# A change to a kernel

A Trainium2 kernel in Tile. Each change is traced through the code before it is run; then its result is given, and at the end why.

## The inputs

From the reference program:

~~~python
kernel_name = 'mk_metaformer_d2_conv_nchw256_4e482f'
~~~

The reference program's inputs, by name, type and shape:

~~~text
x: float32 [4, 256, 64, 64]
L0_conv_w_off: float32 [27, 256, 3, 3]
L0_conv_b_off: float32 [27]
L0_conv_w_conv: float32 [256, 256, 3, 3]
L0_ffn_U_i: float32 [256, 256]
L0_ffn_V_i: float32 [256, 256]
L0_ffn_b_i: float32 [256]
L0_ffn_U_f: float32 [256, 256]
L0_ffn_V_f: float32 [256, 256]
L0_ffn_b_f: float32 [256]
L0_ffn_U_c: float32 [256, 256]
L0_ffn_V_c: float32 [256, 256]
L0_ffn_b_c: float32 [256]
L0_ffn_U_o: float32 [256, 256]
L0_ffn_V_o: float32 [256, 256]
L0_ffn_b_o: float32 [256]
L1_conv_w: float32 [256, 3]
L1_conv_gamma: float32 [256]
L1_conv_beta: float32 [256]
L1_conv_running_mean: float32 [256]
L1_conv_running_var: float32 [256]
L1_ffn_U_i: float32 [256, 256]
L1_ffn_V_i: float32 [256, 256]
L1_ffn_b_i: float32 [256]
L1_ffn_U_f: float32 [256, 256]
L1_ffn_V_f: float32 [256, 256]
L1_ffn_b_f: float32 [256]
L1_ffn_U_c: float32 [256, 256]
L1_ffn_V_c: float32 [256, 256]
L1_ffn_b_c: float32 [256]
L1_ffn_U_o: float32 [256, 256]
L1_ffn_V_o: float32 [256, 256]
L1_ffn_b_o: float32 [256]
~~~

## The kernel

This version passes the check below. Parts that the changes do not touch are left out, as marked.

~~~python
from contextlib import ExitStack
import numpy as np
import concourse.bass as bass
import concourse.tile as tile
from concourse import bass_isa, mybir
from concourse._compat import with_exitstack
from concourse.bass import ds
from concourse.masks import make_identity
F32 = mybir.dt.float32
I32 = mybir.dt.int32
BF16 = mybir.dt.bfloat16
AF = mybir.ActivationFunctionType
# ... lines 13 to 16 left out
P = 128
B, C, H, W = 4, 256, 64, 64
T = H * W
NC = C // P
K = 9
NOM = 27
R = H // 2
NTILE = 2 * W
BLOCK = 3 * NOM
OC = 8
NB = 8
RING = 40
TX, TY = W + 1, H + 2
NENT = TX * TY
WARM = 16
FIRST = 4
# ... lines 33 to 43 left out
def norm_of(nc, pool, st, eps, width=None):
# ... lines 45 to 60 left out
def prepare(tc, pools, const, wts_, x_in, table, errands):
    after = pools["after"]
    nc = Ordered(tc.nc, after)
    ident, from_above, from_below = const
    woff, bias, grid = wts_
    vp, ps_tr, ps_ac, ps_ms, ps_a, ps_b, sm, cm_p, yp = (
        pools[n] for n in ("v", "tr", "acc", "misc", "ga", "gb", "small", "cm", "y")
# ... lines 68 to 91 left out
    def taps(zp, b0, nb, c, xt, first, last):
        lo, hi = max(c - 1, b0), min(c + 2, b0 + nb)
        for e in range(2):
            for k in range(NC):
                nc.tensor.matmul(
# ... lines 97 to 101 left out
                    skip_group_check=True,
                )
    def offsets(p, z):
        o, half = divmod(p, OC)
        if half == 0:
            om[o] = ps_tr.tile([P, 2, OC, NOM], F32, name="om", tag="tr")
        for e in range(2):
            for ky in range(3):
                nc.tensor.matmul(
# ... lines 111 to 115 left out
                    skip_group_check=True,
# ... lines 117 to 160 left out
    N = len(groups)
    blocks = [(max(c - 1, 0), min(c + n + 1, W)) for c, n in groups]
# ... lines 163 to 179 left out
    sts, norms = {}, {}
# ... lines 181 to 185 left out
            st = sm.tile([P, 20, 6], F32, name="st", tag="sth")
            sts[gs[-1]] = st, []
        st, of = sts[gs[-1]]
# ... lines 189 to 200 left out
    def to_table(g):
        c, n = groups[g]
        lo, hi = int(g == 0), n + more[g]
        for e, engine in enumerate((nc.sync if g < N - 3 else nc.gpsimd, nc.gpsimd)):
# ... lines 205 to 208 left out
            elif at[g] == 1:
                last = groups[g - 1][1] + more[g - 1]
# ... lines 211 to 213 left out
            for i in range(B):
                rows = tabs[i, :, 1 + e : 1 + H : 2].rearrange("x y c -> y x c")
                own = columns(e, g, lo - 1, hi)[i * R : (i + 1) * R]
                both = bass.AP(own.tensor, own.offset, [own.ap[0], [C, hi - lo], [1, 2 * C]])
                engine.dma_start(rows[:, c + lo : c + hi], both)
    kept = {}
    def summed(g, zp):
# ... lines 221 to 224 left out
        known = [(blocks[g - 1], kept.pop(g - 1))] if g else []
        if g == N - 1:
            known.append(((split - 2, split), early))
        for (lo, hi), x in known:
# ... lines 229 to 278 left out
    banks = {}
    for g, (c, n) in enumerate(groups):
        ps = (ps_ac, ps_ac) if g % 2 == 0 else (ps_a, ps_b)
        tags = ("acc", "acc") if g % 2 == 0 else ("ga", "gb")
        banks[g] = [p.tile([P, 6 * BLOCK], F32, name=f"z{t}", tag=t) for p, t in zip(ps, tags)]
        b0, b1 = blocks[g]
        for j in range(n):
# ... lines 286 to 290 left out
            taps(banks[g], b0, b1 - b0, c + j, now, j == 0, j == n - 1)
            if j == 0:
                if g:
                    summed(g - 1, banks.pop(g - 1))
                stats(g + 3)
            if j == 1 and g > 1:
                offsets(blocks[g - 1][0], kept[g - 1])
        if g + 1 < N:
            to_table(g + 1)
        while there < N and old[there] <= g - 2:
# ... lines 301 to 304 left out
        if g > 2 and errands:
            errands.pop(0)(nc.sync)
        for o in [*om] if g > 1 and blocks[g - 1][0] % OC else []:
            samples(o, om.pop(o))
    summed(N - 1, banks.pop(N - 1))
    offsets(blocks[N - 1][0], kept[N - 1])
    for o in [*om]:
        samples(o, om.pop(o))
    assert not errands
    return plan
class InOrder:
    def __init__(self, tc):
        self.tc, self.last = tc, {}
    def __call__(self, ins):
        i = ins.ins
        if i.engine in self.last:
            self.tc.add_manual_dep(
                i,
                self.last[i.engine],
# ... lines 324 to 326 left out
        self.last[i.engine] = i.name
# ... lines 328 to 344 left out
def lstm_weights(nc, pool, U, V, bias, tag="", errands=None, space=None):
    do = (lambda fetch: fetch(nc.sync)) if errands is None else errands.append
    if space is None:
        Us = pool.tile([P, NC, 3, C], F32, name=f"Us{tag}")
        Vs = pool.tile([P, NC, 3, C], F32, name=f"Vs{tag}")
    else:
        Us, Vs = (
            space[:, i * NC * 3 * C : (i + 1) * NC * 3 * C].rearrange("p (k g c) -> p k g c", k=NC, g=3)
            for i in range(2)
        )
    bs = pool.tile([P, 3, NC], F32, name=f"bs{tag}")
    for g in range(3):
        for w, a in ((Us, U), (Vs, V)):
            do(lambda queue, g=g, w=w, a=a: queue.dma_start(w[:, :, g, :], a[g].rearrange("(k p) m -> p k m", p=P)))
        def fetch(queue, g=g):
            with nc.allow_non_contiguous_dma(reason="256 numbers"):
                queue.dma_start(bs[:, g, :], bias[g].rearrange("(m p) -> p m", p=P))
        do(fetch)
    return Us, Vs, bs
GATES = (2, 0, 1)
SHARED = ((2, 0), (1,))
def project(nc, G, Us, x, shared=SHARED):
    for gs in shared:
        for g in gs:
            for m in range(NC):
                for k in range(NC):
                    nc.tensor.matmul(
                        G[g][:, m],
# ... lines 373 to 376 left out
                        skip_group_check=True,
                    )
def project_two(nc, G, Us, x, half):
    todo = [(g, m, k) for g in GATES for m in range(NC) for k in range(NC)]
    for g, m, k in todo[half * len(todo) // 2 : (half + 1) * len(todo) // 2]:
        out = G[g][:, m]
        if len(x.shape) > 4:
            out = out.rearrange("p n (b i) -> p n b i", i=x.shape[4])
        nc.tensor.matmul(
# ... lines 386 to 390 left out
            skip_group_check=True,
        )
def recur(nc, G, Vs, h, shared=SHARED):
    for gs in shared:
        for g in gs:
            for m in range(NC):
                for k in range(NC):
                    nc.tensor.matmul(
                        G[g][:, m],
                        Vs[:, k, g, m * P : (m + 1) * P],
# ... lines 401 to 403 left out
                        skip_group_check=True,
                    )
def update(nc, pool, shape, G, bs, h, cell, out):
    tg = pool.tile(shape, F32, name="tg", tag="tg")
    ti = pool.tile(shape, F32, name="ti", tag="ti")
    to = pool.tile(shape, F32, name="to", tag="to")
    hc = pool.tile(shape, F32, name="hc", tag="hc")
    th = pool.tile(shape, F32, name="th", tag="th")
    nc.vector.tensor_mul(hc, h, cell)
    for t, g, f in ((tg, 2, AF.Tanh), (ti, 0, AF.Sigmoid)):
        for m in range(NC):
            nc.scalar.activation(t[:, m], G[g][:, m], f, bias=bs[:, g, m : m + 1])
    nc.vector.tensor_mul(tg, tg, ti)
    nc.vector.tensor_add(cell, hc, tg)
    for m in range(NC):
# ... lines 419 to 424 stand in the diff
def shift(nc, to, guess):
    to, guess = segments(to), segments(guess)
    nc.vector.memset(to[:, :, :, 0:1], 0.0)
    nc.vector.tensor_copy(to[:, :, :, 1:R], guess[:, :, :, 0 : R - 1])
class Spare:
    def __init__(self):
        self.todo = {}
    def give(self, engine, slot, us, do, room=lambda: True, urgent=False, soon=False):
        left = self.todo.setdefault(engine, [])
        at = 0 if urgent else sum(t[4] for t in left) if soon else len(left)
        left.insert(at, (slot, us, do, room, urgent or soon))
    def run(self, engine, slot, us, late=6, more=0.0):
        left = self.todo.get(engine, [])
# ... lines 438 to 449 left out
def sample_and_recur(
    tc, pools, const, wconv, x_in, table, plan, x1, x2, weights, cnt, gate, fetches, errands
):
    nc = Ordered(tc.nc, pools["after"])
    ident = const[0]
    Us, Vs, bs = weights
    vp, ps_tr, ps_ac, ps_ms, ps_a, ps_b, sm, st, cm_p, yp = (
        pools[n] for n in ("v", "tr", "acc", "misc", "ga", "gb", "small", "state", "cm", "y")
    )
    ring, squares = pools["ring"], pools["squares"]
    SQUARES = squares.shape[1] // 4
    shape = [P, NC, P]
    spare = Spare()
    give = spare.give
    PAIRS = NTILE * K // 2
    START = 26 - 9 * FIRST // 2
    SAMPLED = range(FIRST, FIRST + NTILE)
    STEPS = len(ORDER)
# ... lines 468 to 472 left out
    def gather(n):
        r = rounds[n] = {"units": [], "sq": [], "w": [], "v": []}
        for i in range(2):
# ... lines 476 to 480 left out
            sq = squares[:, 4 * k : 4 * k + 4].rearrange("p n c -> p (n c)")
# ... lines 482 to 490 left out
    def scale(n):
        r = rounds[n]
        for i in range(2):
            v = vp.tile([P, C], F32, name="v", tag="v", bufs=6)
            nc.scalar.activation(v, r["sq"][i][:, 0:C], AF.Copy, scale=r["w"][i][0])
            r["v"].append(v)
    def combine(n):
        r = rounds[n]
        for q in range(1, 4):
            for v, sq, w in zip(r["v"], r["sq"], r["w"]):
                nc.vector.scalar_tensor_tensor(v, sq[:, q * C : (q + 1) * C], w[q], v, ALU.mult, ALU.add)
    def turn(n):
        r = rounds[n]
        r["tr"] = ps_tr.tile([P, 2, NC, P], F32, name="tr", tag="tr")
        for i in range(2):
            for k in range(NC):
                nc.tensor.transpose(r["tr"][:, i, k], r["v"][i][:, k * P : (k + 1) * P], ident)
    def copy(n):
        r = rounds[n]
        r["vt"] = vp.tile([P, 2, NC, P], F32, name="vt", tag="vt", bufs=3)
        nc.scalar.copy(r["vt"], r["tr"])
    acc = {}
    def convolve(n, slot):
        r = rounds.pop(n)
        for i, (q, kk) in enumerate(r["units"]):
# ... lines 516 to 518 left out
            for k in range(NC):
                nc.tensor.matmul(
                    acc[p][:, j],
                    r["vt"][:, i, k],
                    wconv[:, k, kk, :],
                    start=((j, kk, k) == (0, 0, 0)),
                    stop=(kk == K - 1 and k == NC - 1),
                    skip_group_check=True,
# ... lines 527 to 529 left out
    through = set(range(FIRST))
# ... lines 531 to 534 left out
    sts = {}
    def stat(b):
        if b not in sts:
            sts[b] = [
                sm.tile([P, 2 * NB], F32, name=n, tag=f"{n}b", bufs=4) for n in ("su", "nm", "ss")
            ]
        return sts[b]
    def plus(x, a, b, j):
        su = stat(b)[0]
        nc.vector.scalar_tensor_tensor(x, x, 1.0, a, ALU.mult, ALU.add, accum_out=su[:, j : j + 1])
    def spread(n, k, b, j, slot):
        su, nm, ss = stat(b)
        nc.scalar.activation(nm[:, j : j + k], su[:, j : j + k], AF.Copy, scale=-1.0 / C)
        for i in range(k):
            c = slice(j + i, j + i + 1)
            sq = sm.tile([P, C], F32, name="sq", tag="sqb", bufs=1)
            nc.scalar.activation(sq, place(n + i)[:, 0], AF.Square, bias=nm[:, c], accum_out=ss[:, c])
        left[b].update(range(j, j + k))
        if b < NTILE // NB - 3:
            parts = (0, 2, 4, 6, 2 * NB if b >= 4 else NB)
        elif b < NTILE // NB:
            parts = (0, 2, 4, 6, NB, 2 * NB)
        elif b == NTILE // NB:
            parts = (0, 2, FIRST, NB, NB + NB // 2, 2 * NB)
        elif b == NTILE // NB + 1:
            parts = (NB, NB + NB // 2, 2 * NB)
        else:
            parts = range(NB, 2 * NB + 1, {STEPS // NB + 1: 2, STEPS // NB: 4}.get(b, NB))
        for lo, hi in zip(parts, parts[1:]):
# ... lines 564 to 578 left out
    def norms(b, lo, hi, slot):
# ... lines 580 to 615 left out
        def last(slot):
# ... lines 617 to 671 left out
        cms[n] = cm_p.tile([P, 2, NC, P], F32, name="cm", tag="cm")
# ... lines 673 to 722 left out
        (y, _), (both, _) = result(n, slot), result(0, slot)
# ... lines 724 to 734 left out
    state = {}
    def begin():
        state["cell"] = st.tile(shape, F32, name="cell", tag="cell")
        state["cguess"] = st.tile(shape, F32, name="cguess", tag="cguess")
        state["hguess"] = st.tile(shape, F32, name="hguess", tag="hguess")
        state["h"] = st.tile(shape, F32, name="h", tag="h", bufs=3)
        state["hc"] = st.tile(shape, F32, name="hc", tag="hc")
# ... lines 742 to 744 left out
    G = {}
    def project_part(n, gs):
        cm = cms[n - n % 2][:, n % 2]
# ... lines 748 to 752 left out
        else:
            at, tag = (ps_tr, "tr") if other else (ps_b, "gb")
            G[n][gs[0]] = at.tile([P, NC, P], F32, name="gb", tag=tag)
# ... lines 756 to 759 left out
    def gates_of(n, gs):
        for g, f in gs:
            name = {2: "tg", 0: "ti", 1: "to"}[g]
            state[name] = st.tile(shape, F32, name=name, tag=name)
            for m in range(NC):
                nc.scalar.activation(state[name][:, m], G[n][g][:, m], f, bias=bs[:, g, m : m + 1])
    def added(n, slot):
        h = state.pop(("h", n))
        taken["ms"] += 1
        ht = ps_ms.tile([P, C], F32, name="ht", tag="ms")
        for k in range(NC):
            nc.tensor.transpose(ht[:, k * P : (k + 1) * P], h[:, k], ident)
        def add(slot):
            b, j = divmod(n, NB)
            plus(place(n)[:, 0], ht, b + 2, NB + j)
            taken["ms"] -= 1
            if n % 2:
                nc.sync.dma_start(x2[:, ORDER[n] - 1 : ORDER[n] + 1], place(n - 1, 2))
            if n >= LAST:
                spread(n, 1, b + 2, NB + j, slot)
            else:
                give("ACT", slot + 1, 0.9, lambda s: spread(n, 1, b + 2, NB + j, s))
        give("DVE", slot + 1, 0.48, add, urgent=n >= LAST)
    def core(s, engine):
        us = 0.0
        for n in sorted({max(0, (2 * (s - START - d)) // 9 + e) for d in range(5) for e in (0, 1)}):
# ... lines 786 to 803 left out
            if engine == "ACT":
# ... lines 805 to 807 left out
                if at == 2:
                    gates_of(n, ((1, AF.Sigmoid),))
                    state["th"] = st.tile(shape, F32, name="th", tag="th")
                    nc.scalar.activation(state["th"], state["c"], AF.Tanh)
                    us += 0.9
            if engine == "DVE":
                if at == 1:
                    nc.vector.tensor_mul(state["tg"], state["tg"], state["ti"])
                    nc.vector.tensor_add(state["c"], state["hc"], state["tg"])
                    us += 0.86
                if at == 2:
                    h = state["hguess"] if n == WARM - 1 else st.tile(shape, F32, name="h", tag="h", bufs=3)
                    nc.vector.tensor_mul(h, state["to"], state["th"])
                    if n >= WARM:
                        state["h", n] = h
                    if n == WARM - 1:
                        h = st.tile(shape, F32, name="h", tag="h", bufs=3)
                        shift(nc, h, state["hguess"])
                        shift(nc, state["cell"], state["cguess"])
                        state["c"] = state["cell"]
                    state["h"] = h
                    if n + 1 < STEPS:
                        state["hc"] = st.tile(shape, F32, name="hc", tag="hc")
                        nc.vector.tensor_mul(state["hc"], h, state["c"])
# ... lines 832 to 837 left out
    def fill(engine, s, us):
        if s < PAIRS + 4:
            spare.run(engine, s, BESIDE[engine] - us)
        elif s > step_slot(STEPS - 1) + 3:
            spare.run(engine, s, 9.0)
        else:
            n = max(n for n in range(STEPS) if step_slot(n) <= s)
            most = ALONE if s < step_slot(LAST) else END if s < step_slot(STEPS - 1) else LASTLY
            spare.run(engine, s, most[engine][s - step_slot(n)], 1000, 9.0 if s < PAIRS + 16 else 0.0)
# ... lines 847 to 849 left out
    for p in range(2):
        fetch(FIRST // 2 + p, nc.scalar)
    s = 0
    while s <= step_slot(STEPS) or not spare.empty():
        if s % 9 == 0 and s // 9 + 2 + FIRST // 2 <= STEPS // 2 - 1:
            p = s // 9 + 2 + FIRST // 2
            fetch(p)
            if 2 * p not in SAMPLED:
                b, q = divmod(2 * p, NB)
                give(
# ... lines 860 to 862 left out
                    lambda slot, b=b, q=q // 2: normed(b, q, *normal[b - NTILE // NB], slot),
                    room("xn", 2),
                )
        if s > PAIRS + 16 and errands:
            errands.pop(0)(nc.sync)
        if 0 <= s - 2 < PAIRS:
            copy(s - 2)
# ... lines 870 to 877 left out
        if fetches:
            fetches.pop(0)(nc.scalar)
# ... lines 880 to 891 left out
    held = ((state["cell"], state["cguess"]), (state["h"], state["hguess"]))
    apart = [differences(nc.gpsimd, st, i, pair) for i, pair in enumerate(held)]
    return early, lambda: count_held(nc, st, cnt, apart)
def differences(engine, st, i, pair):
    d = st.tile([P, NC, P], F32, name="dif", tag=("hc", "tg")[i])
# ... lines 897 to 899 left out
def count_held(nc, st, cnt, apart):
    for i, d in enumerate(apart):
        ok = st.tile([P, NC, P], F32, name="ok", tag="th")
        nc.vector.tensor_scalar(
# ... lines 904 to 907 left out
            ALU.is_le,
            ALU.add,
            accum_out=cnt[:, i : i + 1],
        )
def gated_lstm(tc, pools, const, weights, src, dst, cnt, gate):
    nc = Ordered(tc.nc, pools["after"])
    ident = const[0]
    Us, Vs, bs = weights
    rs_y, low_y, (pg, gb), early = gate
    st, cm_p, sm, ps_ms, yp, vp = (pools[n] for n in ("state", "cm", "small", "misc", "y", "v"))
    shape = [P, NC, P]
    ring = pools["ring"][:, 0 : 4 * NB].rearrange("p (b j) c -> p b j c", b=4)
    assert len(ORDER) % RING == 3 * NB and WARM == 2 * NB
    hx = pools["ring"][:, 4 * NB : 5 * NB]
    SQ = 32
    through_dram = {n: pools["dram"].tile([4, P, 2, C], F32, name=f"{n}d") for n in "xh"}
    N, NBATCH = len(ORDER), len(ORDER) // NB
    def load(b):
        if b < NBATCH:
            t0 = ORDER[b * NB]
            nc.sync.dma_start(ring[:, (b + 1) % 4], src[:, t0 : t0 + NB])
    def store(b, lo=0, hi=NB):
        t0 = ORDER[b * NB]
        nc.sync.dma_start(dst[:, t0 + lo : t0 + hi], ring[:, (b + 1) % 4, lo:hi])
    sts, normal, turned, cms, styles = {}, {}, {}, {}, {}
    def gated(b, j):
        if b >= NBATCH:
# ... lines 935 to 941 stand in the diff
        elif (b, j) in styles:
            d = styles.pop((b, j))
        else:
            d = yp.tile([P, C], F32, name="d", tag="y")
# ... lines 946 to 960 stand in the diff
                lo, _ = part(b, j)
                normalize(nc, xn[:, i], ring[:, (b + 1) % 4, j], *normal[b, lo], j - lo)
            turned[b, p] = xn
    def squares(out, x):
        nc.vector.transpose(
            out.rearrange("p (a k i) -> p a k i", k=NC, i=SQ), x.rearrange("p k (a i) -> p a k i", i=SQ)
        )
    def across(queue, name, slot, out, x):
        d = through_dram[name][slot % 4]
        queue.dma_start(d, x)
        to = d.rearrange("(b j) n (a q) -> a j n b q", b=P // SQ, a=P // SQ)
# ... lines 972 to 977 stand in the diff
            for i in range(2):
                squares(sq[:, i], xn[:, i].rearrange("p (k q) -> p k q", k=NC))
            cm = cm_p.tile([P, 2, C], F32, name="cm", tag="cm")
            across(nc.sync, "x", b * NB // 2 + p, cm, sq)
            cms[b, p] = cm.rearrange("p n (b k i) -> p n k b i", k=NC, i=SQ)
        elif b < NBATCH:
            xn = turned.pop((b, p))
            pt = ps_ms.tile([P, 2, NC, P], F32, name="xt", tag="ys")
            for i in range(2):
                for k in range(NC):
                    nc.tensor.transpose(pt[:, i, k], xn[:, i, k * P : (k + 1) * P], ident)
            turned[b, p] = pt
    def keep(b, p):
# ... lines 991 to 997 stand in the diff
        b, p = n // NB, n % NB // 2
        if half == 0:
            one = ("ga", "gb")[n // 2 % 2]
            banks[n] = {
# ... lines 1002 to 1007 stand in the diff
    def gates_at(n):
        return {g: bank[:, :, n % 2] for g, bank in banks[n - n % 2].items()}
    cell = st.tile(shape, F32, name="cell", tag="cell")
    cguess = st.tile(shape, F32, name="cguess", tag="cguess")
    hguess = st.tile(shape, F32, name="hguess", tag="hguess")
    hc = st.tile(shape, F32, name="hc", tag="hc")
    nc.gpsimd.memset(cguess, 0.0)
    nc.gpsimd.memset(hc, 0.0)
    for b in range(2, 4):
# ... lines 1017 to 1021 left out
    c, last = cguess, None
    for j in range(FIRST, FIRST + 4):
        gated(0, j)
    norms(0, FIRST)
    ready(0, FIRST // 2)
    norm(0, FIRST // 2 + 1)
    project_half(FIRST, 0)
    turn(0, FIRST // 2 + 1)
    project_half(FIRST, 1)
    keep(0, FIRST // 2 + 1)
    for j in range(NB // 2):
# ... lines 1033 to 1050 stand in the diff
        nc.vector.tensor_add(x, x, hx[:, j].rearrange("p (b k i) -> p k b i", k=NC, i=SQ))
        if j % 4 == 3:
            store(b, j - 3, j + 1)
        if j == NB - 1:
            load(b + 4)
    def tiles(b, lo, n):
        for j in range(lo, lo + n):
            gated(b, j)
    def style(b, lo, n):
        for j in range(lo, lo + n):
            d = styles[b, j] = early[ORDER[FIRST + (b * NB + j - FIRST) % (2 * NB - FIRST)]]
# ... lines 1062 to 1081 left out
    def spare(b, j):
        for which, *of in AT_FIRST.get(b * NB + j, ()):
            which(*of)
        if b < 2:
            return
        late = int(b == 2)
        if j == 0 and not late:
            norms(b + 1)
        if 1 + late <= j <= 4 + late:
            norm(b + 1, j - 1 - late)
        if 2 + late <= j <= 5 + late:
            turn(b + 1, j - 2 - late)
            keep(b + 1, j - 2 - late)
# ... lines 1095 to 1103 stand in the diff
        out = hguess if n == WARM - 1 else st.tile(shape, F32, name="h", tag="h", bufs=3)
        for t, g, f in ((tg, 2, AF.Tanh), (ti, 0, AF.Sigmoid), (to, 1, AF.Sigmoid)):
            for m in range(NC):
# ... lines 1107 to 1113 stand in the diff
            h = st.tile(shape, F32, name="h", tag="h", bufs=3)
            shift(nc, h, hguess)
            shift(nc, cell, cguess)
            c = cell
        if n + 1 < N:
# ... lines 1119 to 1124 stand in the diff
                store(last[0], 0, NB // 2)
        if len(adds) > 3 or adds and b == NBATCH - 1:
            add(*adds.pop(0))
        if j == NB - 1 and b < 2:
# ... lines 1129 to 1134 stand in the diff
    count_held(nc, st, cnt, [differences(nc.vector, st, i, x) for i, x in enumerate(((cell, cguess), (h, hguess)))])
class Gate:
    def __init__(self, tc, pools, const, params):
        self.tc, self.pools, self.const, self.params = tc, pools, const, params
        kp = pools["keep"]
        self.low = kp.tile([P, NTILE], F32, name="glow", tag="glow")
        self.rs = kp.tile([P, NTILE], F32, name="grs", tag="grs")
        self.mx = kp.tile([P, 2, C], F32, name="gmx", tag="gmx")
        self.lanes = kp.tile([P, 2, 2, C], F32, name="lanes", tag="lanes")
        self.pq = None
        self.own = kp.tile([P, B], F32, name="own", tag="own")
    def scaled(self, nc, gamma, rvar):
        nc.vector.tensor_scalar(rvar, rvar, 1e-5, None, ALU.add)
        ws, scale, rmean, beta = self.params
        nc.vector.tensor_mul(scale, gamma, inv_sqrt(nc, self.pools["small"], rvar, NC))
        for k in range(NC):
            nc.vector.tensor_scalar(ws[:, k], ws[:, k], scale[:, k : k + 1], None, ALU.mult)
        nc.vector.tensor_mul(rmean, rmean, scale)
        nc.vector.tensor_sub(beta, beta, rmean)
    def begin(self):
# ... lines 1155 to 1157 left out
        ident = self.const[0]
        nc.vector.tensor_reduce(self.own, ident.rearrange("p (i r) -> p i r", i=B), AX.X, ALU.add)
    def add(self, nc, x, tiles, sums):
        new = self.pq is None
        if new:
            self.pq = self.pools["misc"].tile([P, 2, NC, B], F32, name="pq", tag="ys")
        for q in sums:
            for k in range(NC):
                for i in tiles:
                    nc.tensor.matmul(
                        self.pq[:, q, k],
                        x[:, q, i, k * P : (k + 1) * P],
                        self.own,
                        start=(new and q + k + i == 0),
                        stop=(len(tiles) == 1 and q + k == 2),
                        skip_group_check=True,
                    )
    def gates(self, early, meanwhile):
        nc = Ordered(self.tc.nc, self.pools["after"])
        ident = self.const[0]
        sm, ps_ms, wk = (self.pools[n] for n in ("small", "misc", "median"))
        space = self.pools["squares"].rearrange("p n c -> p (n c)")
        ws, scale, rmean, beta = self.params
        NU = NC * 3
# ... lines 1182 to 1184 left out
        steps = wk.tile([P, B - 1, NU], BF16, name="steps", tag="steps")
        nc.gpsimd.memset(ones, 1.0)
        nc.gpsimd.memset(less, -1.0)
        for j in range(NU):
            nc.gpsimd.memset(steps[:, :, j : j + 1], float(j))
# ... lines 1190 to 1196 left out
        for k in range(NC):
            nc.tensor.transpose(pm[:, k], mx[:, k * P : (k + 1) * P], ident)
# ... lines 1199 to 1203 left out
        nc.vector.tensor_scalar(me, pq[:, 0].rearrange("p k i -> p i k"), 1.0 / T, None, ALU.mult)
        va = wk.tile([P, B * NC], F32, name="va", tag="va")
        va3 = va.rearrange("p (i k) -> p i k", i=B)
        nc.vector.scalar_tensor_tensor(va3, me, float(T), me, ALU.mult, ALU.mult)
        nc.vector.tensor_sub(va3, pq[:, 1].rearrange("p k i -> p i k"), va3)
        nc.vector.tensor_scalar(va, va, 1.0 / (T - 1.0), 1e-30, ALU.mult, ALU.max)
        r = inv_sqrt(nc, sm, va, B * NC)
        nc.vector.tensor_mul(u[:, :, :, 2], va3, r.rearrange("p (i k) -> p i k", i=B))
        uf = u.rearrange("p i k s -> p i (k s)")
        columns = u.rearrange("p i k s -> p (i k s)")
        ub = space[:, 0 : B * P * NU].rearrange("p (g n) -> p g n", n=4 * P)
        banks = [(at, self.pools[at]) for at in ("acc", "acc", "tr", "tr", "ga", "gb")]
        own = []
        for g, (tag, ps) in enumerate(banks):
            bank = ps.tile([P, 4 * P], F32, name=f"u{tag}", tag=tag)
            for n in range(4):
                c = 4 * g + n
                nc.tensor.transpose(
                    bank[:, n * P : (n + 1) * P], columns[:, c : c + 1].to_broadcast([P, P]), ident
                )
            if g == 1:
                nc.vector.tensor_copy(ub[:, g], bank)
# ... lines 1226 to 1232 stand in the diff
        net = wk.tile([P, NU], F32, name="net", tag="net")
        both = wk.tile([P, NU], F32, name="both", tag="both")
        cols = self.pools["ga"].tile([P, 4 * P], F32, name="cols", tag="ga")[:, 0 : IN_ROWS * NU]
        nc.tensor.matmul(cols, ones, steps, start=True, stop=False, skip_group_check=True)
        for i in range(IN_ROWS):
            each_ub = space[:, i * P * NU : (i + 1) * P * NU]
            for j in range(NU):
                cmp = self.pools["cm"].tile([P, 2, NC, P], F32, name="cmp", tag="cm")
                cmp = cmp.rearrange("p a k q -> p (a k q)").bitcast(BF16)[:, 0 : (NU - j) * P]
                nc.vector.tensor_scalar(
                    cmp, each_ub[:, j * P :], uf[:, i, j : j + 1], None, ALU.is_le, ALU.add, accum_out=le[:, i, j : j + 1]
                )
                for k in range(j + 1, NU):
                    at = i * NU + k
                    nc.tensor.matmul(
                        cols[:, at : at + 1],
                        cmp[:, (k - j) * P : (k - j + 1) * P],
                        less,
                        start=False,
# ... lines 1252 to 1262 stand in the diff
        nc.tensor.matmul(idle[:, 0, 0:2], ident, le[:, 0, 0:2], start=True, stop=True)
        def turn_over(n):
# ... lines 1265 to 1272 stand in the diff
            nc.vector.tensor_scalar(here[:, n], le, float(place), BIG, ALU.is_le, ALU.mult)
        nc.vector.scalar_tensor_tensor(
            here, here, -1.0, uf.unsqueeze(1).to_broadcast([P, 2, B, NU]), ALU.mult, ALU.subtract
        )
        nc.vector.tensor_reduce(pick, here, AX.X, ALU.max)
        mid = wk.tile([P, 2, B], F32, name="mid", tag="mid")
        nc.gpsimd.partition_all_reduce(
            mid.rearrange("p n i -> p (n i)"), pick.rearrange("p n i -> p (n i)"), P, bass_isa.ReduceOp.max
        )
        med = wk.tile([P, B], F32, name="med", tag="med")
        nc.vector.tensor_add(med, mid[:, 0], mid[:, 1])
        e = wk.tile([P, B, NU], F32, name="e", tag="e")
        e3 = wk.tile([P, B, NU], F32, name="e3", tag="e3")
        nc.vector.scalar_tensor_tensor(
            e, med.unsqueeze(2).to_broadcast([P, B, NU]), 0.5, uf, ALU.mult, ALU.add
# ... lines 1288 to 1290 left out
        nc.vector.tensor_mul(e3, e3, each(ws.rearrange("p k s -> p (k s)"), NU))
        z = wk.tile([P, B, NC], F32, name="z", tag="z")
        nc.vector.tensor_reduce(z, e3.rearrange("p i (k s) -> p i k s", k=NC), AX.X, ALU.add)
# ... lines 1294 to 1296 left out
        for k in range(NC):
            nc.scalar.activation(
                G2[:, k].rearrange("p (i r) -> p i r", i=B), z[:, :, k : k + 1].to_broadcast([P, B, R]), AF.Sigmoid
            )
            nc.tensor.transpose(pg[:, k * P : (k + 1) * P], G2[:, k], ident)
        turn_over(10)
        gb = self.pools["keep"].tile([P, C], F32, name="gb", tag="gb")
        nc.scalar.copy(gb, pg)
        return self.rs, self.low, (pg, gb), early
def rstd(nc, out, var, eps):
    nc.scalar.activation(out, var, AF.Sqrt, bias=eps)
# ... lines 1308 to 1311 left out
def over_chunks(ap):
    a = ap.unsqueeze(1)
    return a.to_broadcast([a.shape[0], NC, *a.shape[2:]])
def project_all(nc, G, Us, x):
    for g in GATES:
        for m in range(NC):
            for k in range(NC):
                nc.tensor.matmul(
                    G[g][:, m],
# ... lines 1321 to 1324 left out
                    skip_group_check=True,
                )
def recur_all(nc, G, Vs, h):
    for g in GATES:
        for m in range(NC):
            for k in range(NC):
                nc.tensor.matmul(
                    G[g][:, m],
                    Vs[:, k, g, m * P : (m + 1) * P],
# ... lines 1334 to 1336 left out
                    skip_group_check=True,
                )
def lstm_in_order(tc, X, const, U, V, bias):
    nc = tc.nc
    _, mean_w, _, eps5 = const
    shape = [P, NC, B]
    with ExitStack() as ctx:
        wp = ctx.enter_context(tc.tile_pool(name="ow", bufs=1))
        wk = ctx.enter_context(tc.tile_pool(name="ok", bufs=2))
        st = ctx.enter_context(tc.tile_pool(name="os", bufs=3))
        ps_g = ctx.enter_context(tc.tile_pool(name="op_g", bufs=1, space=PSUM))
        ps_s = ctx.enter_context(tc.tile_pool(name="op_s", bufs=2, space=PSUM))
        Us, Vs, bs = lstm_weights(nc, wp, U, V, bias)
        hist = wp.tile([P, NC, B, W + 1], F32, name="hist")
        cell = wp.tile(shape, F32, name="ocell")
        nc.vector.memset(hist[:, :, :, W : W + 1], 0.0)
        nc.vector.memset(cell, 0.0)
        X5 = X.rearrange("p k b (x y) -> p k b x y", y=H)
        with tc.For_i(0, H, 1) as i:
# ... lines 1356 to 1368 left out
            G = [ps_g.tile([P, NC, B, W], F32, name=f"oG{g}") for g in range(3)]
            project_all(nc, G, Us, d)
            nc.vector.tensor_copy(hist[:, :, :, 0:1], hist[:, :, :, W : W + 1])
            for t in range(W):
                recur_all(nc, [g[:, :, :, t] for g in G], Vs, hist[:, :, :, t])
                update(nc, st, shape, [g[:, :, :, t] for g in G], bs, hist[:, :, :, t], cell, hist[:, :, :, t + 1])
# ... lines 1375 to 1377 left out
def channel_gate(tc, X, const, w, gamma, beta, mean, var):
    nc = tc.nc
    _, mean_w, eps6, eps5 = const
    NB = 512
    NU = NC * 3
    BIG = 3.0e38
    with ExitStack() as ctx:
        wp = ctx.enter_context(tc.tile_pool(name="gw", bufs=1))
        dram = ctx.enter_context(tc.tile_pool(name="gd", bufs=2, space=DRAM))
        yp = ctx.enter_context(tc.tile_pool(name="gy", bufs=1))
        wk = ctx.enter_context(tc.tile_pool(name="gk", bufs=2))
        ps = ctx.enter_context(tc.tile_pool(name="gp", bufs=4, space=PSUM))
# ... lines 1390 to 1399 left out
        for b in range(B):
# ... lines 1401 to 1425 left out
            uf = u.rearrange("p k s -> p (k s)")
            nc.sync.dma_start(ud, uf)
            ub = wk.tile([P, P * NU], F32, name="ub", tag="ub")
            nc.sync.dma_start(ub, ud.rearrange("(a p) s -> a (p s)", a=1).to_broadcast([P, P * NU]))
            lt = wk.tile([P, NU], F32, name="lt", tag="lt")
            le = wk.tile([P, NU], F32, name="le", tag="le")
            cmp = wk.tile([P, P * NU], F32, name="cmp", tag="cmp")
            for j in range(NU):
                nc.vector.tensor_scalar(cmp, ub, uf[:, j : j + 1], None, ALU.is_lt, ALU.add, accum_out=lt[:, j : j + 1])
                nc.vector.tensor_scalar(cmp, ub, uf[:, j : j + 1], None, ALU.is_le, ALU.add, accum_out=le[:, j : j + 1])
            pick = wk.tile([P, 2], F32, name="pick", tag="pick")
            for i, place in enumerate((P * NU // 2 - 1, P * NU // 2)):
                here = wk.tile([P, NU], F32, name="here", tag="here")
                cand = wk.tile([P, NU], F32, name="cand", tag="cand")
                nc.vector.tensor_scalar(here, lt, float(place), None, ALU.is_le)
                nc.vector.scalar_tensor_tensor(here, le, float(place), here, ALU.is_gt, ALU.mult)
                nc.vector.tensor_mul(cand, uf, here)
                nc.vector.tensor_scalar(here, here, 1.0, BIG, ALU.subtract, ALU.mult)
# ... lines 1444 to 1448 left out
            nc.vector.tensor_scalar(med, mid[:, 0:1], mid[:, 1:2], 0.5, ALU.add, ALU.mult)
# ... lines 1450 to 1456 left out
            nc.vector.tensor_reduce(z, e3, AX.X, ALU.add)
# ... lines 1458 to 1461 left out
            nc.scalar.activation(gate, z, AF.Sigmoid)
            for k in range(NC):
                x = X[:, k, b, 0:T]
                nc.vector.scalar_tensor_tensor(x, y[:, k, :], gate[:, k : k + 1], x, ALU.mult, ALU.add)
def in_order(tc, x1, out, ffn, gate):
    nc = tc.nc
    with ExitStack() as ctx:
        cp = ctx.enter_context(tc.tile_pool(name="oc", bufs=1))
        X = cp.tile([P, NC, B, T], F32, name="X")
        ident = cp.tile([P, P], F32, name="oident")
        make_identity(nc, ident)
# ... lines 1473 to 1478 left out
        const = (ident, mean_w, eps6, eps5)
        def each_tile():
            for t in range(NTILE):
                e, x = divmod(t, W)
                yield t, [X[:, :, im, x * H + e : (x + 1) * H : 2] for im in range(B)]
        with ExitStack() as ctx2:
            tp = ctx2.enter_context(tc.tile_pool(name="oin", bufs=2))
            ps = ctx2.enter_context(tc.tile_pool(name="oin_p", bufs=2, space=PSUM))
            for t, cols in each_tile():
# ... lines 1488 to 1490 left out
                for k in range(NC):
                    nc.tensor.transpose(pt[:, k], a[:, k * P : (k + 1) * P], ident)
# ... lines 1493 to 1497 left out
        with ExitStack() as ctx2:
            tp = ctx2.enter_context(tc.tile_pool(name="oout", bufs=2))
            ps = ctx2.enter_context(tc.tile_pool(name="oout_p", bufs=2, space=PSUM))
            for t, cols in each_tile():
# ... lines 1502 to 1505 left out
                for k in range(NC):
                    nc.tensor.transpose(pt[:, k * P : (k + 1) * P], c[:, k], ident)
# ... lines 1508 to 1511 left out
def metaformer_kernel(ctx: ExitStack, tc: tile.TileContext, a: dict, out: bass.AP):
    nc = tc.nc
    fp = ctx.enter_context(tc.tile_pool(name="flag", bufs=1))
    dr = ctx.enter_context(tc.tile_pool(name="dram", bufs=1, space=DRAM))
    cnt = fp.tile([P, 2, 2], F32, name="cnt")
    x1 = dr.tile([P, NTILE, C], F32, name="x1d")
    x2 = dr.tile([P, NTILE, C], F32, name="x2d")
    ffn = [[[a[f"L{layer}_ffn_{kind}_{g}"] for g in "ioc"] for kind in "UVb"] for layer in range(2)]
    gate = [a[f"L1_conv_{n}"] for n in ("w", "gamma", "beta", "running_mean", "running_var")]
    with ExitStack() as main:
        def pool(name, bufs, space=None):
            kw = {} if space is None else {"space": space}
            return main.enter_context(tc.tile_pool(name=name, bufs=bufs, **kw))
        cp = pool("const", 1)
        pools = {
            "v": pool("v", 4),
            "small": pool("small", 2),
            "state": pool("state", 1),
            "cm": pool("cm", 6),
# ... lines 1531 to 1540 left out
        ident = cp.tile([P, P], F32, name="ident")
        pools["identity"] = a["ident"]
        from_above, from_below = (cp.tile([P, P], F32, name=n) for n in ("from_above", "from_below"))
        const = (ident, from_above, from_below)
        pools["ring"] = cp.tile([P, RING, C], F32, name="ring")
        pools["squares"] = cp.tile([P, RING, C], F32, name="squares")
        pools["numbers"] = lambda table: table.rearrange("e (c a) -> (e c) a", a=1)
        pools["after"] = InOrder(tc)
        woff = cp.tile([P, NC, K * NOM], F32, name="woff")
        pools["w_off"] = a["w_off"].rearrange("(n p) k o -> p n (k o)", p=P)
        bias = cp.tile([P, NOM], F32, name="bias")
        pools["b_off"] = a["b_off"].rearrange("(a o) -> a o", a=1).to_broadcast([P, NOM])
# ... lines 1553 to 1558 stand in the diff
            lstm_weights(nc, cp, *ffn[n], tag=n, errands=errands[n], space=pools["plan"] if n else None)
            for n in range(2)
        ]
        ws = cp.tile([P, NC, 3], F32, name="ws")
        gamma, beta, rmean, rvar = vec = [
            cp.tile([P, NC], F32, name=name) for name in ("gamma", "beta", "rmean", "rvar")
        ]
        scale = cp.tile([P, NC], F32, name="scale")
        gt = Gate(tc, pools, const, (ws, scale, rmean, beta))
        gt.raw = gamma, rvar
# ... lines 1569 to 1573 left out
        plan = prepare(
# ... lines 1575 to 1577 left out
            (woff, bias, (a["grid"], a["first"])),
            a["x"],
            table,
            [lambda queue: queue.dma_start(wconv, w_conv), lambda queue: gt.begin(), gate_weights],
        )
        early, held = sample_and_recur(
            tc, pools, const, wconv, a["x"], table, plan, x1, x2, weights[0], cnt[:, 0], gt, *errands
        )
        gated_lstm(tc, pools, const, weights[1], x2, out, cnt[:, 1], gt.gates(early, held))
    held = fp.tile([P, 1], F32, name="held")
    nc.vector.tensor_reduce(held, cnt.rearrange("p l i -> p (l i)"), AX.X, ALU.add)
# ... lines 1589 to 1605 left out
def tiles_of(x):
    return np.ascontiguousarray(x.reshape(B, W, R, 2, C).transpose(0, 2, 3, 1, 4)).reshape(P, NTILE, C)
def from_tiles(r):
    return r.reshape(B, R, 2, W, C).transpose(0, 3, 1, 2, 4).reshape(B, W, H, C)
def kernel(**inputs):
# ... lines 1611 to 1618 left out
    w = host.pop("L0_conv_w_off").reshape(NOM, C, K)[om][:, :, taps.reshape(3, 3)[::-1].reshape(K)]
    host["w_off"] = np.ascontiguousarray(w.transpose(1, 2, 0))
    host["b_off"] = np.ascontiguousarray(host.pop("L0_conv_b_off")[om])
    w = host.pop("L0_conv_w_conv").reshape(C, C, K)[:, :, taps]
    host["w_conv"] = np.ascontiguousarray(w.transpose(1, 2, 0))
    host["grid"], host["first"] = sampling_grid()
    host["ident"] = np.eye(P, dtype=np.float32)
    nc = bacc.Bacc("TRN2", target_bir_lowering=False, num_devices=1)
    aps = {
        n: nc.dram_tensor(f"in_{n}_dram", v.shape, mybir.dt.from_np(v.dtype), kind="ExternalInput").ap()
        for n, v in host.items()
    }
    out = nc.dram_tensor("out_0_dram", (P, NTILE, C), F32, kind="ExternalOutput").ap()
# ... lines 1632 to 1635 left out
~~~

## The check

Each version is built for the chip and then run in the instruction-level simulator with its race detector on. The run must end, and the outputs must be finite and agree with the reference within bounds. A version can fail by a data race, a semaphore race, a deadlock, NaN or inf, wrong values, a read of memory that it has not written, or a refusal by the build. The simulator fills memory that was never written with NaN and refuses most reads of bytes that still belong to an earlier tile. Tile gives a tile its slot at its first write; tiles of one tag take their slots in the order in which the code first writes them, while other ready work may be reordered; a deadlock over slots is found when the kernel is built. The race detector takes semaphore waits and drains, with what follows from them, as order. Queue order serves between TensorE's matmuls and transposes, except in the row-tile case below; on another engine it does not order a compute instruction's write after an earlier compute instruction's read, whatever the distance. It also counts as data races, when nothing orders them, two engines on one PSUM bank and 32-partition quadrant, reads included; two matmuls from different row tiles of one tiling mode into one bank and quadrant; and two Pool instructions in which different Q7 cores both read or both write the same 16 partitions, the cores being counted from each operand's start partition. A wait on an engine's compute instruction covers its earlier compute instructions. Most reads of SBUF or PSUM bytes last written under another tensor's name are refused, padding included.

## Change 1, to the kernel above

~~~diff
--- before.py
+++ after.py
@@ -419,6 +419,20 @@
         nc.scalar.activation(to[:, m], G[1][:, m], AF.Sigmoid, bias=bs[:, 1, m : m + 1])
     nc.scalar.activation(th, cell, AF.Tanh)
     nc.vector.tensor_mul(out, to, th)
+def recur_by_half(nc, G, Vs, h):
+    cell = [(m, g) for m in range(NC) for g in GATES[:2]]
+    out = [(m, GATES[2]) for m in range(NC)]
+    for gates in (cell, out):
+        for k in range(NC):
+            for m, g in gates:
+                nc.tensor.matmul(
+                    G[g][m],
+                    Vs[:, k, g, m * P : (m + 1) * P],
+                    h[k],
+                    start=False,
+                    stop=(k == NC - 1),
+                    skip_group_check=True,
+                )
 def segments(x):
     return x.rearrange("p k (i r) -> p k i r", i=B)
 ORDER = [*range(NTILE - WARM, NTILE), *range(NTILE)]
@@ -935,7 +949,7 @@
             return
         t, x = ORDER[b * NB] + j, ring[:, (b + 1) % 4, j]
         lo, hi = part(b, j)
-        if j == lo:
+        if j == lo and not known(b, j // 2):
             sts[b, lo] = sm.tile([P, 20, 6], F32, name="st", tag="sth")[:, : hi - lo]
         if b < 2:
             d = early[t]
@@ -946,15 +960,17 @@
             normalize(nc, d, x, rs_y, low_y, t)
         nc.vector.tensor_mul(d, d, pg if b == 0 and j == FIRST else gb)
         nc.vector.tensor_add(x, x, d)
+        if known(b, j // 2):
+            return
         nc.vector.bn_stats(sts[b, lo][:, j - lo], x)
     def part(b, j):
-        parts = {0: (FIRST, NB), 1: (0, NB // 2, NB)}.get(b, (0, NB))
+        parts = {0: (FIRST, NB), 1: (0, NB // 2, NB), NBATCH - 2: (0, FIRST, NB)}.get(b, (0, NB))
         return next((lo, hi) for lo, hi in zip(parts, parts[1:]) if j < hi)
     def norms(b, lo=0):
-        if b < NBATCH:
+        if b < NBATCH and (b, lo) in sts:
             normal[b, lo] = norm_of(nc, sm, sts.pop((b, lo)), 1e-5, 20)
     def norm(b, p):
-        if b < NBATCH:
+        if b < NBATCH and not known(b, p):
             xn = yp.tile([P, 2, C], F32, name="xn", tag="xn")
             for i in range(2):
                 j = 2 * p + i
@@ -972,6 +988,8 @@
         for a in range(P // SQ):
             queue.dma_start(out[a * SQ : (a + 1) * SQ].rearrange("p n (b q) -> p n b q", b=P // SQ), to[a])
     def turn(b, p):
+        if known(b, p):
+            return
         if 2 < b < NBATCH:
             xn = turned.pop((b, p))
             sq = vp.tile([P, 2, C], F32, name="sqx", tag="vt", bufs=3)
@@ -991,7 +1009,21 @@
         if b < min(3, NBATCH):
             cms[b, p] = cm_p.tile([P, 2, NC, P], F32, name="cm", tag="cm")
             nc.scalar.copy(cms[b, p], turned.pop((b, p)))
-    banks = {}
+    banks, saved = {}, {}
+    SAME = NTILE
+    homes = [
+        t[:, i * 12 * P : (i + 1) * 12 * P].rearrange("p (b w n q) -> p b w n q", b=3, w=2, n=2)
+        for t in (pools["wconv"].rearrange("p k o c -> p (k o c)"), pools["squares"].rearrange("p n c -> p (n c)"))
+        for i in range(3)
+    ]
+    def save(n, gates):
+        if n < WARM:
+            if n not in saved:
+                saved[n] = homes[(n - FIRST) // 2]
+            for g in gates:
+                nc.scalar.copy(saved[n][:, 2] if g == 1 else saved[n][:, 0:NC, GATES.index(g)], banks[n][g])
+    def known(b, p):
+        return b * NB + 2 * p >= FIRST + SAME
     def project_half(n, half):
         if n >= N:
             return
@@ -1002,6 +1034,17 @@
                 g: pools[at].tile([P, NC, 2, P], F32, name=f"g{at}", tag=at)
                 for g, at in zip(GATES, ("acc", "tr", one))
             }
+        if known(b, p):
+            for i in ((0, 1), (2,))[half]:
+                nc.tensor.matmul(
+                    banks[n][GATES[i]].rearrange("p w n q -> p (w n q)"),
+                    ident,
+                    saved[n - SAME][:, i].rearrange("p w n q -> p (w n q)"),
+                    start=True,
+                    stop=False,
+                    skip_group_check=True,
+                )
+            return
         project_two(nc, banks[n], Us, cms[b, p], half)
         if half == 1:
             del cms[b, p]
@@ -1033,18 +1076,25 @@
         gated(1, j)
     norms(1, 0)
     blocks, adds = {}, []
+    def turned_by_squares(to, out):
+        if not isinstance(out, list):
+            squares(to, out)
+            return
+        to = to.rearrange("p (a k i) -> p a k i", k=NC, i=SQ)
+        for k in range(NC):
+            nc.vector.transpose(to[:, :, k], out[k].rearrange("p (a i) -> p a i", i=SQ))
     def put(b, j, out):
         if b < NBATCH - 1:
             if j % 2 == 0:
                 blocks[b, j] = vp.tile([P, 2, C], F32, name="sqh", tag="vt", bufs=3)
-            squares(blocks[b, j - j % 2][:, j % 2], out)
+            turned_by_squares(blocks[b, j - j % 2][:, j % 2], out)
             if j % 2:
                 across(nc.gpsimd, "h", (b * NB + j) // 2, hx[:, j - 1 : j + 1], blocks.pop((b, j - 1)))
                 adds.extend([(b, j - 1), (b, j)])
             return
         ht = ps_ms.tile([P, C], F32, name="ht", tag="ms")
         for k in range(NC):
-            nc.tensor.transpose(ht[:, k * P : (k + 1) * P], out[:, k], ident)
+            nc.tensor.transpose(ht[:, k * P : (k + 1) * P], out[k] if isinstance(out, list) else out[:, k], ident)
         nc.vector.tensor_add(ring[:, (b + 1) % 4, j], ring[:, (b + 1) % 4, j], ht)
     def add(b, j):
         x = ring[:, (b + 1) % 4, j].rearrange("p (k b i) -> p k b i", k=NC, i=SQ)
@@ -1095,9 +1145,55 @@
         of = ((), (0,), (1,), (2,), (3,), (4,), (5, 6), (7,)), ((), (), (0,), (1,), (2,), (3,), (4, 5), (6, 7))
         for t in of[late][j]:
             gated(b + 2, t)
+    state = {}
+    def halves(tag):
+        t = st.tile(shape, F32, name=tag, tag=tag)
+        return [t[:, k] for k in range(NC)]
+    def by_half(n, b, j):
+        nonlocal last
+        if not state:
+            state["h"] = [h[:, k] for k in range(NC)]
+            state["hc"] = [hc[:, k] for k in range(NC)]
+            state["c"] = [c[:, k] for k in range(NC)]
+        apart = [banks[n - n % 2][g][:, :, n % 2] for g in GATES]
+        G = {2: [x[:, 0] for x in apart[:NC]], 0: [x[:, 1] for x in apart[:NC]], 1: [apart[2][:, m] for m in range(NC)]}
+        recur_by_half(nc, G, Vs, state["h"])
+        tg, ti, to, th = (halves(t) for t in ("tg", "ti", "to", "th"))
+        cs, hcs = state["c"], state["hc"]
+        state["out"] = st.tile(shape, F32, name="h", tag="h", bufs=3)
+        out = [state["out"][:, k] for k in range(NC)]
+        def act(t, g, f, m):
+            nc.scalar.activation(t[m], G[g][m], f, bias=bs[:, g, m : m + 1])
+        def cell_of(m):
+            nc.vector.tensor_mul(tg[m], tg[m], ti[m])
+            nc.vector.tensor_add(cs[m], hcs[m], tg[m])
+        for m in range(NC):
+            act(tg, 2, AF.Tanh, m)
+            act(ti, 0, AF.Sigmoid, m)
+        for m in range(NC):
+            cell_of(m)
+        for m in range(NC):
+            act(to, 1, AF.Sigmoid, m)
+            nc.scalar.activation(th[m], cs[m], AF.Tanh)
+        for m in range(NC):
+            nc.vector.tensor_mul(out[m], to[m], th[m])
+            if n + 1 < N:
+                nc.vector.tensor_mul(hcs[m], out[m], cs[m])
+        state["h"] = out
+        project_half(n - n % 2 + 2, n % 2)
+        put(*last)
+        if last[:2] == (NBATCH - 1, NB // 2 - 1):
+            store(last[0], 0, NB // 2)
+        if len(adds) > 3 or adds and b == NBATCH - 1:
+            add(*adds.pop(0))
+        last = (b, j, out)
+        spare(b, j)
     for n in range(FIRST, N):
         b, j = divmod(n, NB)
         G = gates_at(n)
+        if n >= FIRST + SAME:
+            by_half(n, b, j)
+            continue
         if n > FIRST:
             recur(nc, G, Vs, h, [(g,) for g in GATES])
         tg, ti, to, th = (st.tile(shape, F32, name=t, tag=t) for t in ("tg", "ti", "to", "th"))
@@ -1107,7 +1203,11 @@
                 nc.scalar.activation(t[:, m], G[g][:, m], f, bias=bs[:, g, m : m + 1])
         nc.vector.tensor_mul(tg, tg, ti)
         nc.vector.tensor_add(c, hc, tg)
+        if n == FIRST:
+            save(n, (2, 0))
         nc.scalar.activation(th, c, AF.Tanh)
+        if n == FIRST:
+            save(n, (1,))
         nc.vector.tensor_mul(out, to, th)
         h = out
         if n == WARM - 1:
@@ -1119,6 +1219,8 @@
             hc = st.tile(shape, F32, name="hc", tag="hc")
             nc.vector.tensor_mul(hc, h, c)
         project_half(n - n % 2 + 2, n % 2)
+        if n % 2:
+            save(n + 1, (0,))
         if last is not None:
             put(*last)
             if last[:2] == (NBATCH - 1, NB // 2 - 1):
@@ -1129,6 +1231,8 @@
             load(b + 4)
         last = (b, j, out) if n >= WARM else None
         spare(b, j)
+        save(n - n % 2 + 2, ((2,), (1,))[n % 2])
+    h = state["out"]
     put(*last)
     assert not adds
     store(last[0], NB // 2, NB)
@@ -1226,7 +1330,7 @@
             else:
                 nc.scalar.copy(ub[:, g], bank)
         meanwhile()
-        IN_ROWS = B - 1
+        IN_ROWS, OWN = B - 1, 2
         minus = wk.tile([P, NU], F32, name="minus", tag="minus")
         nc.scalar.activation(minus, uf[:, IN_ROWS], AF.Copy, scale=-1.0)
         le = wk.tile([P, B, NU], F32, name="le", tag="le")
@@ -1252,11 +1356,17 @@
                         stop=(i == IN_ROWS - 1 and j == NU - 2),
                         skip_group_check=True,
                     )
-        for j in range(NU):
+        last_ub = space[:, IN_ROWS * P * NU : B * P * NU]
+        for j in range(OWN):
+            cmp = self.pools["cm"].tile([P, 2, NC, P], F32, name="cmp", tag="cm")
+            cmp = cmp.rearrange("p a k q -> p (a k q)").bitcast(BF16)[:, 0 : NU * P]
+            nc.vector.tensor_scalar(
+                cmp, last_ub, uf[:, IN_ROWS, j : j + 1], None, ALU.is_le, ALU.add, accum_out=le[:, IN_ROWS, j : j + 1]
+            )
+        for j in range(OWN, NU):
             sg = self.pools["y"].tile([P, P * NU], F32, name="sg", tag="y")
             c = slice(j, j + 1)
-            each_ub = space[:, IN_ROWS * P * NU : B * P * NU]
-            nc.scalar.activation(sg, each_ub, AF.Sign, bias=minus[:, c], accum_out=net[:, c])
+            nc.scalar.activation(sg, last_ub, AF.Sign, bias=minus[:, c], accum_out=net[:, c])
             nc.scalar.activation(sg, sg, AF.Square, accum_out=both[:, c])
         nc.vector.tensor_add(le[:, 0:IN_ROWS], le[:, 0:IN_ROWS], cols.rearrange("p (i n) -> p i n", n=NU))
         idle = self.pools["acc"].tile([P, 2, C], F32, name="idle", tag="acc")
@@ -1265,8 +1375,8 @@
             for _ in range(n):
                 nc.tensor.matmul(idle, ident, self.pools["squares"][:, RING - 2 :], start=True, stop=True)
         turn_over(4)
-        nc.vector.tensor_add(net, net, both)
-        nc.vector.tensor_scalar(le[:, IN_ROWS], net, -0.5, float(P * NU), ALU.mult, ALU.add)
+        nc.vector.tensor_add(net[:, OWN:], net[:, OWN:], both[:, OWN:])
+        nc.vector.tensor_scalar(le[:, IN_ROWS, OWN:], net[:, OWN:], -0.5, float(P * NU), ALU.mult, ALU.add)
         pick = wk.tile([P, 2, B], F32, name="pick", tag="pick")
         here = wk.tile([P, 2, B, NU], F32, name="here", tag="here")
         for n, place in enumerate((P * NU // 2 - 1, P * NU // 2)):
@@ -1553,6 +1663,7 @@
         wconv = cp.tile([P, NC, K, C], F32, name="wconv")
         table = dr.tile([B * NENT, 2 * C], F32, name="table")
         w_conv = a["w_conv"].rearrange("(n p) k o -> p n k o", p=P)
+        pools["wconv"] = wconv
         pools["plan"] = cp.tile([P, NTILE * 5 * K], F32, name="plan")
         errands = [[], []]
         weights = [
~~~

### Trace

**Step 1. The diff in order.**
- `recur_by_half` is new: recurrence matmuls for gates 2 and 0, then gate 1, into `G[g][m]`.
- `gated`, `norm` and `turn` skip work where `known(b, p)` holds, `norms` where `(b, lo)` is not in `sts`, and `part` splits batch `NBATCH - 2`.
- `homes`, `saved` and `save` add views of `wconv` and `squares`, filled by ScalarE from the PSUM projection banks.
- `project_half` has an identity matmul from `saved` for known steps.
- `turned_by_squares` and `put` accept a list of halves.
- `by_half` runs the steps from 132; the main loop adds `save` calls, a `continue`, and `h = state["out"]`.
- `gates`: rows `j < OWN` of the last image are counted on VectorE.
- `pools["wconv"]` is published.

**Step 2. Do the repeated steps name the same tiles?** `ORDER` is 112..127 followed by 0..127, so N = 144 and NBATCH = 18. Step 4 is tile 116; step 132 is `ORDER[132]` = 132 − 16 = 116. Step 143 and step 15 are both 127. `known` holds from b*8 + 2p = 132, which is batch 16 from p = 2 and all of batch 17. Each tile is normalized on its own, and the recurrence is not part of a saved projection if the copy comes early enough. The indices agree.

**Step 3. Are the homes in bounds?** `wconv` has 2·9·256 = 4608 words per partition, exactly 3·12·128. `squares` has 40·256 = 10240, of which 4608 are taken. Saved n are 4, 6, ..., 14, because `save` tests `n < WARM`; (n − 4)//2 runs 0..5 over six homes. Each home is 3·2·2·128 = 1536 words. Both are the original tensors under their own names, so Tile sees the earlier readers: the convolution matmuls on `wconv`, `last_ub` and `turn_over` on `squares`.

**Step 4. Is every copy taken before a recurrence adds to the bank?** First pair: n = 4 skips `recur`, since the test is `n > FIRST`, then `save(4, (2, 0))` and `save(4, (1,))` come before step 5. Next pair: `project_half(6, 0)` at n = 4 issues six of twelve matmuls, all of gate 2 and m = 0 of gate 0; `save(6, (2,))` takes only gate 2. At n = 5 `project_half(6, 1)` finishes gates 0 and 1, then `save(6, (0,))` and `save(6, (1,))`. The `recur` of step 6 comes later in the program, a write after a tracked read. At n = 13 the same calls complete home 14. At n = 14 and 15 the argument is 16, and nothing is copied. Every element of all homes gets written.

**Step 5. Does the layout survive the round trip?** Gates 2 and 0 go to `saved[n][:, 0:NC, GATES.index(g)]`, so axis b is m and w is the gate, 0 for gate 2 and 1 for gate 0. Gate 1 goes to `saved[n][:, 2]`, with w as m. On return, bank `GATES[i]` receives `saved[n - SAME][:, i]`. `by_half` reads `apart[:NC]` as m = 0 and 1, with `x[:, 0]` for gate 2 and `x[:, 1]` for gate 0, and `apart[2][:, m]` for gate 1. These match.

**Step 6. Is the identity matmul legal?** The moving operand is 128×512 fp32 in SBUF and the output is 512 fp32, one whole bank; the Trainium skill's PSUM page allows exactly that. `start=True` clears the bank's bits and then sets them for all 512 columns. Later `start=False` matmuls therefore add. Each bank is restarted just once per pair, so no second group clears it.

**Step 7. Can ScalarE read a bank while TensorE writes it?** Bank `acc` now holds gates 2 and 0 of m = 0. All cell matmuls precede `act(tg, ...)` in the program, and Tile orders two engines on one bank of one tensor, not merely on the same columns. The gate 1 matmuls write a third bank. Step n + 1 writes the bank's other columns after those reads, under the same tracking. The next pair's projection goes to other slots: two for `acc` and `tr`, alternating `ga`/`gb`. `save` ends its reads before the next use, so no slot cycle appears.

**Step 8. First trip of `by_half`, n = 132.** `state` is empty; `h`, `hc` and `c` come from step 131, which computed `hc` because n + 1 < N. `c` is `cell` since step 15. `hcs[m]` and `cs[m]` are rewritten in place. The rewrite of `hcs[m]` follows `cell_of` through ScalarE's `th` and `out`, so a wait chain orders it. The rewrite of `cs[m]` next step reads `hcs[m]`, the product that last read `cs[m]`, and also waits on TensorE and ScalarE. `last` is nonlocal and carries an AP on this trip and a list from the next; both branches exist.

**Step 9. Middle and last trips.** In batch 16, `turned_by_squares` splits [P, 8 blocks] into two calls on [P, 4, 32], with `to[:, :, k]` the same places as before. In batch 17 the halves are transposed by TensorE. At n = 143 the next projection returns on `n >= N`, and `hc` is not updated. The final `put` gets the list, and `count_held` gets `state["out"]`. The skipped loop tail concerns `b < 2`.

**Step 10. Is any skipped value still asked for?** Batch 16 allocates `sts[16, 0]` with four entries; j = 0..3 fill them. `norms(16)` at batch 15 pops them and `norm` uses p = 0, 1. For p = 2, 3 `norm` and `turn` skip, `project_half` returns before `project_two`, and `keep` acts only for b < 3. Batch 17 has no `sts`, which `(b, lo) in sts` covers. `x` still gets its style before the return.

**Step 11. The gate count.** `cmp` as BF16 holds 1024 elements, 768 are used. `le[:, IN_ROWS, 0:2]` counts is_le directly. The other four columns remain 768 − (net + both)/2, the same count. `net` and `both` columns 0 and 1 stay unwritten, but every read is `[:, OWN:]`. The existing `each_ub` inside the row loop is untouched. This closes.

**Step 12. Does anything live use `squares` below word 4608 during the second stage?** `ub` takes 0..3071 and is finished in `gates`; `turn_over` reads the last 512 words. The buffers of `early`, which `style` also writes, come from left-out lines, so their place cannot be settled here. No printed line puts them in `squares` rows 0..17.

**Step 13. Weighing.** No printed line yields a fault. The riskiest new access is the read of `saved[n - SAME]` in `project_half`, whose homes the `save` calls at n = 4..13 fill ahead of each `recur`. The remaining doubt is the unseen place of `early`; an overlap there could give wrong values. The forecast is a pass.

Verdict before the run: it passes the check (chance of passing: 77 in 100).

### Result

The version passed the check.

## Why change 1 passed

A near version read memory that it had not written, or went out of bounds:

~~~text
RuntimeError: Attempt to read data for sbuf tensor net_27494 (id: 3400) accessed memory that's partially uninitialized
~~~

From that version to this one:

~~~diff
--- before.py
+++ after.py
@@ -1376,5 +1376,5 @@
                 nc.tensor.matmul(idle, ident, self.pools["squares"][:, RING - 2 :], start=True, stop=True)
         turn_over(4)
-        nc.vector.tensor_add(net, net, both)
+        nc.vector.tensor_add(net[:, OWN:], net[:, OWN:], both[:, OWN:])
         nc.vector.tensor_scalar(le[:, IN_ROWS, OWN:], net[:, OWN:], -0.5, float(P * NU), ALU.mult, ALU.add)
         pick = wk.tile([P, 2, B], F32, name="pick", tag="pick")
~~~

Each saved bank and each gate count must be written before it is read. The easiest place to slip is `OWN = 2` in `gates`. Columns 0 and 1 of the last image now go straight to `le[:, IN_ROWS, j : j + 1]`, while `for j in range(OWN, NU)` fills only columns 2 to 5 of `net` and `both`. Both tiles are P by 6, and nothing printed before the add writes their columns 0 and 1.

The near version kept `nc.vector.tensor_add(net, net, both)`, which reads all six columns. Its message names `net_27494` as "partially uninitialized", and that is the operand with two unwritten columns. `both` has the same gap, but the message does not name it. The passing line, `nc.vector.tensor_add(net[:, OWN:], net[:, OWN:], both[:, OWN:])`, reads four written columns, as does the following `tensor_scalar`, which writes `le[:, IN_ROWS, OWN:]`. So all six columns of that row of `le` are set once. Before the change the full-width add was safe because the ScalarE loop ran `for j in range(NU)`.

The rule comes from the check and the message: most reads of unwritten bytes are refused, even where the result is never used. In the near version, the sums in columns 0 and 1 would have had no later reader. A chip was not run.

`save` copies each bank before its `recur` adds to it.

The trace in hindsight. Step 11 decided the point that the near version got wrong: "`net` and `both` columns 0 and 1 stay unwritten, but every read is `[:, OWN:]`". Recounted, 768 of 1024 BF16 elements are used and four columns, 2 to 5, remain for ScalarE. Step 13 ranked `saved[n - SAME]` as the riskiest access; step 4 shows each home written before its `recur`, with homes for n = 4 to 14.

Step 12 rested on left-out lines for the place of `early`. Step 7's two slots for `acc` and `tr` were inferred, since the pool lines are left out.

To carry over. When a change moves some columns of a per-column loop to another path, check every later whole-tile read of the buffers that loop filled, even where the extra columns are never used afterwards.
